# A change to a kernel

A Trainium2 kernel in Tile for eight cores. Each change is traced through the code before it is run; then its result is given, and at the end why.

## The inputs

From the reference program:

~~~python
kernel_name = 'mk_seq_preln_d1_jaxref_r4_01d07f'
~~~

The reference program's inputs, by name, type and shape, before any split over the cores:

~~~text
L0_attn_x: bfloat16 [16, 512, 256]
L0_attn_W_in: bfloat16 [768, 256]
L0_attn_W_out: bfloat16 [256, 384]
L0_attn_A_log: bfloat16 [384, 8]
L0_attn_B: bfloat16 [384, 8]
L0_attn_C: bfloat16 [384, 8]
L0_attn_ln_in_g: bfloat16 [256]
L0_attn_ln_in_b: bfloat16 [256]
L0_attn_ln_out_g: bfloat16 [256]
L0_attn_ln_out_b: bfloat16 [256]
L0_ffn_w1: bfloat16 [8, 1024, 256]
L0_ffn_w2: bfloat16 [8, 256, 512]
L0_ffn_router_w: bfloat16 [8, 256]
~~~

## The kernel

This version passes the check below.

~~~python
from concourse import mybir
import concourse.bass as bass
from concourse.dve_ops import TENSOR_MUL_SAT
from concourse.libnrt import PhysicalAddress
from concourse.replica_groups import get_dma_mask_from_physical, logical_to_physical_core_id
F32 = mybir.dt.float32
BF = mybir.dt.bfloat16
FH = mybir.dt.float16
U16 = mybir.dt.uint16
I32 = mybir.dt.int32
OP = mybir.AluOpType
AF = mybir.ActivationFunctionType
AX = mybir.AxisListType
D = 256
DI = 384
NG = 24
YS = 64.0
EPS = 1e-5
LN001 = -4.605170185988091
LN09 = -0.10536051565782628
TANH5 = 0.9999092042625951
def input_shard_spec():
    return {"L0_attn_x": (("core_a", "core_b", "hbm"), None, None)}
def kernel(tc, ins, outs):
    nc = tc.nc
    v, s, g, t = nc.vector, nc.scalar, nc.gpsimd, nc.tensor
    out = outs[0]
    x_d = ins["L0_attn_x"][:, :, :].flatten_outer_dims()
    with (
        tc.sbuf_pool(name="cst", bufs=1) as cp,
        tc.sbuf_pool(name="wrk", bufs=2) as wp,
        tc.psum_pool(name="ps", bufs=1) as pp,
    ):
        fctx = tc.sbuf_pool(name="front", bufs=1)
        fp = fctx.__enter__()
        keep = ("big", "every", "x2", "xb", "z2", "pos", "pw", "cnt0", "cnt1", "cnt2", "cnt3", "ixs0", "ixs1", "ixs2", "ixs3", "idb", "idh", "fin", "woutT", "gof",
                "rwT", "jr", "jm", "neghalf", "tri", "ones", "sel16", "e256", "rmp")
        def ct(shape, dt, name):
            return (cp if name in keep else fp).tile(shape, dt, name=name, tag=name)
        x = ct([128, 8, D], BF, "x")
        xv = x_d.rearrange("(c j) d -> c j d", j=8)
        nc.sync.dma_start(x[:, 0:4, :], xv[:, 0:4, :])
        nc.sync.dma_start(x[:, 4:8, :], xv[:, 4:8, :])
        winT = ct([128, 2, 768], BF, "winT")
        nc.sync.dma_start_transpose(winT[:], ins["L0_attn_W_in"][:, :])
        woutT = ct([128, 3, D], BF, "woutT")
        nc.sync.dma_start_transpose(woutT[:], ins["L0_attn_W_out"][:, :])
        big = ct([128, 5, 8192], FH, "big")
        w1v = [big[:, q, :].bitcast(BF).rearrange("p (e k f) -> p e k f", e=4, k=2) for q in (0, 2)]
        w2T = big[:, 4, :].bitcast(BF).rearrange("p (e m d) -> p e m d", e=8, m=4)
        for e in range(8):
            nc.sync.dma_start_transpose(w1v[e // 4][:, e % 4, :, :], ins["L0_ffn_w1"][e])
            nc.sync.dma_start_transpose(w2T[:, e, :, :], ins["L0_ffn_w2"][e])
        every = ct([128, 4, 8, 512], BF, "every")
        evf = every[:].rearrange("p q r f -> p (q r f)")
        g.memset(evf[:, 12288:16384], 0.0)
        g.memset(evf[:, 4608:6144], 0.0)
        def yv(q, a, n):
            return big[:, q, a : a + n]
        par = ct([16, 3, NG, 8], BF, "par")
        for i, n in enumerate(("L0_attn_A_log", "L0_attn_B", "L0_attn_C")):
            s.dma_start(par[:, i, :, :], ins[n][:, :].rearrange("(g p) d -> p g d", p=16))
        gb = ct([128, 2, 2], BF, "gb")
        for i, n in enumerate(("L0_attn_ln_in_g", "L0_attn_ln_in_b")):
            s.dma_start(gb[:, i, :], ins[n][:].rearrange("(k p) -> p k", p=128))
        rw = ct([8, D], BF, "rw")
        s.dma_start(rw[:], ins["L0_ffn_router_w"][:, :])
        gob = ct([128, 2, D], BF, "gob")
        for i, n in enumerate(("L0_attn_ln_out_g", "L0_attn_ln_out_b")):
            s.dma_start(gob[:, i, :], ins[n][:].unsqueeze(0).to_broadcast([128, D]))
        ramp = ct([128, 128], F32, "ramp")
        g.iota(ramp[:], [[1, 128]], base=0, channel_multiplier=-1, allow_small_or_imprecise_dtypes=True)
        idh = ct([128, 128], FH, "idh")
        v.tensor_scalar(idh[:], ramp[:], 0.0, None, OP.is_equal)
        idb = ct([128, 128], BF, "idb")
        v.tensor_scalar(idb[:], ramp[:], 0.0, None, OP.is_equal)
        r3 = ramp[:].rearrange("q (a b) -> q a b", b=16)
        eq = ct([128, 8, 16], F32, "eq")
        v.tensor_scalar(eq[:], r3, 0.0, None, OP.is_equal)
        dlt = ct([128, 16], F32, "dlt")
        v.tensor_reduce(dlt[:], eq[:].rearrange("q a b -> q b a"), AX.X, OP.add)
        jm = ct([128, 8], F32, "jm")
        v.tensor_reduce(jm[:], eq[:], AX.X, OP.add)
        jr = ct([128, 8], F32, "jr")
        g.iota(jr[:], [[1, 8]], base=0, channel_multiplier=0, allow_small_or_imprecise_dtypes=True)
        jj = ct([128, 8], F32, "jj")
        jcol = ct([128, 1], F32, "jcol")
        v.tensor_tensor(jj[:], jm[:], jr[:], OP.mult)
        v.tensor_reduce(jcol[:], jj[:], AX.X, OP.add)
        sg = ct([128, 8], F32, "sg")
        v.memset(sg[:], 1.0)
        v.memset(sg[:, 1::2], -1.0)
        sgp = ct([128, 1], F32, "sgp")
        v.tensor_tensor(jj[:], jm[:], sg[:], OP.mult)
        v.tensor_reduce(sgp[:], jj[:], AX.X, OP.add)
        m7 = ct([128, 1], F32, "m7")
        v.tensor_scalar(m7[:], jcol[:], -1.0, 7.0, OP.mult, OP.add)
        dj = ct([128, 8], F32, "dj")
        v.tensor_scalar(dj[:], jr[:], jcol[:], None, OP.subtract)
        msg = ct([128, 8], F32, "msg")
        v.tensor_scalar(msg[:], dj[:], 0.0, sgp[:], OP.is_ge, OP.mult)
        v.tensor_tensor(msg[:], msg[:], sg[:], OP.mult)
        v.tensor_scalar(dj[:], dj[:], 0.0, None, OP.max)
        jp1 = ct([128, 8], F32, "jp1")
        v.tensor_scalar(jp1[:], jr[:], 1.0, None, OP.add)
        tri = ct([128, 128], BF, "tri")
        v.tensor_scalar(tri[:], ramp[:], 0.0, None, OP.is_gt)
        ones = ct([128, 128], BF, "ones")
        v.memset(ones[:], 1.0)
        sel16 = ct([128, 128], F32, "sel16")
        v.tensor_copy(sel16[:].rearrange("c (a b) -> c a b", b=16), dlt[:].unsqueeze(1).to_broadcast([128, 8, 16]))
        e256 = ct([128, 8], F32, "e256")
        v.tensor_scalar(e256[:], jr[:], 256.0, -1.0, OP.mult, OP.add)
        rmp = ct([128, 256], FH, "rmp")
        g.iota(rmp[:], [[1, 256]], base=0, channel_multiplier=0, allow_small_or_imprecise_dtypes=True)
        sel = ct([16, 128], BF, "sel")
        v.tensor_copy(sel[:].rearrange("p (j q) -> p j q", q=16), idb[0:16, 0:16].unsqueeze(1).to_broadcast([16, 8, 16]))
        pA = pp.tile([128, 512], F32, name="pA", tag="g0")
        pB = pp.tile([128, 512], F32, name="pB", tag="g1")
        pf = par[:].rearrange("p i g d -> p (i g d)")
        t.matmul(pA[:, 0:384], sel[:], pf[:, 0:384], start=True, stop=True)
        t.matmul(pB[:, 0:192], sel[:], pf[:, 384:576], start=True, stop=True)
        lnd = ct([128, NG, 8], F32, "lnd")
        v.tensor_scalar(lnd[:].rearrange("q g d -> q (g d)"), pA[:, 0:192], LN001, 0.0, OP.max, OP.min)
        v.tensor_scalar(lnd[:], lnd[:], LN09, None, OP.add)
        bw = ct([128, NG, 8], F32, "bw")
        wv = ct([128, NG, 8], F32, "wv")
        s.activation(bw[:].rearrange("q g d -> q (g d)"), pA[:, 192:384], AF.Copy, scale=0.1 * YS)
        v.tensor_tensor(wv[:].rearrange("q g d -> q (g d)"), bw[:].rearrange("q g d -> q (g d)"), pB[:, 0:192], OP.mult)
        def dmul(eng, dst, vals, msk):
            eng.tensor_tensor(
                dst.rearrange("q g (a p) -> q (g a) p", p=16),
                vals[:].rearrange("q g a -> q (g a)").unsqueeze(2).to_broadcast([128, NG * 8, 16]),
                msk[:].unsqueeze(1).to_broadcast([128, NG * 8, 16]),
                OP.mult,
            )
        dltL = ct([128, 16], F32, "dltL")
        v.tensor_scalar(dltL[:], dlt[:], sgp[:], -1.0, OP.mult, OP.mult)
        eL = ct([128, NG, 8], F32, "eL")
        s.activation(eL[:], lnd[:], AF.Exp, scale=m7[:])
        Lm = yv(1, 0, 3072).rearrange("p (g c) -> p g c", g=NG)
        dmul(g, Lm, eL, dltL)
        tmp = ct([128, NG, 8], F32, "tmp")
        lnds = ct([128, NG], F32, "lnds")
        wds = ct([128, NG], F32, "wds")
        jmb = jm[:].unsqueeze(1).to_broadcast([128, NG, 8])
        v.tensor_tensor(tmp[:], lnd[:], jmb, OP.mult)
        v.tensor_reduce(lnds[:], tmp[:], AX.X, OP.add)
        v.tensor_tensor(tmp[:], wv[:], jmb, OP.mult)
        v.tensor_reduce(wds[:], tmp[:], AX.X, OP.add)
        e3 = ct([128, NG, 8], F32, "e3")
        v.tensor_tensor(e3[:], lnds[:].unsqueeze(2).to_broadcast([128, NG, 8]), jp1[:].unsqueeze(1).to_broadcast([128, NG, 8]), OP.mult)
        s.activation(e3[:], e3[:], AF.Exp)
        d8 = ct([128, NG], F32, "d8")
        v.tensor_copy(d8[:], e3[:, :, 7])
        D8 = evf[:, 0:3072].bitcast(FH).rearrange("p (g c) -> p g c", g=NG)
        s.activation(D8, d8[:].unsqueeze(2).to_broadcast([128, NG, 128]), AF.Copy)
        v.memset(D8.rearrange("q g (b c) -> q g b c", b=2)[:, :, :, 0], 0.0)
        v.tensor_tensor(e3[:], e3[:], wds[:].unsqueeze(2).to_broadcast([128, NG, 8]), OP.mult)
        sgn = ct([128, 8], F32, "sgn")
        v.tensor_scalar(sgn[:], sg[:], -1.0, None, OP.mult)
        v.tensor_tensor(e3[:], e3[:], sgn[:].unsqueeze(1).to_broadcast([128, NG, 8]), OP.mult)
        W3 = yv(1, 3072, 3072).rearrange("p (g c) -> p g c", g=NG)
        dmul(g, W3, e3, dlt)
        eK = evf[:, 3072:4608].bitcast(FH).rearrange("p (a f) -> p a f", a=8)
        for a in range(8):
            s.activation(eK[:, a, :], lnd[:].rearrange("q g d -> q (g d)"), AF.Exp, scale=dj[:, a : a + 1])
        v.tensor_tensor(eK[:], eK[:], wv[:].rearrange("q g d -> q (g d)").unsqueeze(1).to_broadcast([128, 8, NG * 8]), OP.mult)
        kv = ct([128, 8, NG], F32, "kv")
        v.tensor_reduce(kv[:], eK[:].rearrange("q a (g d) -> q a g d", d=8), AX.X, OP.add)
        kv2 = ct([128, NG, 8], F32, "kv2")
        v.tensor_tensor(kv2[:], kv[:].rearrange("q a g -> q g a"), msg[:].unsqueeze(1).to_broadcast([128, NG, 8]), OP.mult)
        Km = yv(3, 0, 3072).rearrange("p (g c) -> p g c", g=NG)
        dmul(v, Km, kv2, dlt)
        pR = pp.tile([128, 2, 8], BF, name="pR", tag="u0")
        rwT = ct([128, 2, 8], BF, "rwT")
        for k in range(2):
            t.transpose(pR[:, k, :], rw[:, k * 128 : (k + 1) * 128], idb[0:8, 0:8])
        v.tensor_copy(rwT[:], pR[:])
        gbf = ct([128, 2, 2], F32, "gbf")
        v.tensor_copy(gbf[:], gb[:])
        xb = ct([128, 8, D], F32, "xb")
        g.tensor_tensor(xb[:], x[:], gob[:, 1, :].unsqueeze(1).to_broadcast([128, 8, D]), OP.add)
        gof = ct([128, D], F32, "gof")
        v.tensor_copy(gof[:], gob[:, 0, :])
        neghalf = ct([128, 8], F32, "neghalf")
        v.memset(neghalf[:], -0.5)
        st1 = ct([128, 8, 6], F32, "st1")
        mv1 = ct([128, 8, 2], F32, "mv1")
        for j in range(8):
            v.bn_stats(st1[:, j, :], x[:, j, :])
            v.bn_aggr(mv1[:, j, :], st1[:, j, :])
        vv = ct([128, 8], F32, "vv")
        v.tensor_scalar(vv[:], mv1[:, :, 1], 1.0 + EPS, EPS * EPS, OP.mult, OP.add)
        r1 = ct([128, 8], F32, "r1")
        g.tensor_tensor(r1[:], vv[:], neghalf[:], OP.pow)
        nm1 = ct([128, 8], F32, "nm1")
        v.scalar_tensor_tensor(nm1[:], mv1[:, :, 0], -1.0, r1[:], OP.mult, OP.mult)
        xh = yv(3, 6144, 2048).rearrange("p (j d) -> p j d", j=8)
        for j in range(8):
            v.tensor_scalar(xh[:, j, :], x[:, j, :], r1[:, j : j + 1], nm1[:, j : j + 1], OP.mult, OP.add)
        xnT = yv(1, 6144, 2048).rearrange("p (k j c) -> p k j c", k=2, j=8)
        for k in range(2):
            for h in range(2):
                pT = pp.tile([128, 4, 128], FH, name="pT", tag="dy"[(h + k) % 2])
                for jj4 in range(4):
                    t.transpose(pT[:, jj4, :], xh[:, 4 * h + jj4, k * 128 : (k + 1) * 128], idh[:])
                o = xnT[:, k, 4 * h : 4 * h + 4, :]
                if h == 0:
                    s.activation(o, pT[:], AF.Identity, scale=gbf[:, 0, k : k + 1], bias=gbf[:, 1, k : k + 1])
                else:
                    v.tensor_scalar(o, pT[:], gbf[:, 0, k : k + 1], gbf[:, 1, k : k + 1], OP.mult, OP.add)
        X = evf[:, 6144:9216].bitcast(FH).rearrange("p (g j c) -> p g j c", g=NG, j=8)
        T = evf[:, 9216:12288].bitcast(FH).rearrange("p (g j c) -> p g j c", g=NG, j=8)
        for j in range(8):
            pX = pp.tile([128, 512], F32, name="pX", tag="g%d" % (j % 2))
            pG = pp.tile([128, 512], F32, name="pG", tag="u%d" % (j % 2))
            for k in range(2):
                t.matmul(pX[:, 0:384], xnT[:, k, j, :], winT[:, k, 0:384], start=(k == 0), stop=(k == 1))
            for k in range(2):
                t.matmul(pG[:, 0:384], xnT[:, k, j, :], winT[:, k, 384:768], start=(k == 0), stop=(k == 1))
            v.tensor_scalar(X[:, :, j, :], pX[:, 0:384].rearrange("c (g p) -> c g p", p=16), 5.0, -5.0, OP.min, OP.max)
            s.activation(T[:, :, j, :], pG[:, 0:384].rearrange("c (g p) -> c g p", p=16), AF.Tanh)
        Tf = T[:].rearrange("c g j p -> c (g j p)")
        for h in range(2):
            v.tensor_scalar(Tf[:, h * 1536 : h * 1536 + 1536], Tf[:, h * 1536 : h * 1536 + 1536], TANH5, -TANH5, OP.min, OP.max)
        xT = yv(3, 3072, 3072).rearrange("p (g c) -> p g c", g=NG)
        for q in range(3):
            pT2 = pp.tile([128, 8, 128], FH, name="pT2", tag="dy"[q % 2])
            for gg in range(8):
                t.transpose(pT2[:, gg, :], X[:, q * 8 + gg, :, :].rearrange("c j p -> c (j p)"), idh[:])
            o = xT[:, q * 8 : q * 8 + 8, :]
            i = pT2
            for half in range(2):
                if half == 0:
                    s.activation(o[:, 0:4], i[:, 0:4], AF.Copy)
                else:
                    v.tensor_copy(o[:, 4:8], i[:, 4:8])
        Z = ct([128, 8, NG, 16], FH, "Z")
        for q in range(6):
            pu = pp.tile([128, 512], F32, name="pu", tag="g%d" % (q % 2))
            for gg in range(4):
                gi = q * 4 + gg
                t.matmul(pu[:, gg * 128 : gg * 128 + 128], Lm[:, gi, :], xT[:, gi, :], start=True, stop=True)
            S = wp.tile([128, 513], FH, name="S", tag="S")
            v.tensor_tensor_scan(
                S[:, 1:513],
                D8[:, q * 4 : q * 4 + 4, :].rearrange("q g c -> q (g c)"),
                pu[:], 0.0, OP.mult, OP.add,
            )
            v.memset(S[:, 0:512].rearrange("q (a c) -> q a c", c=64)[:, :, 0], 0.0)
            py = pp.tile([128, 512], F32, name="py", tag="u%d" % (q % 2))
            for gg in range(4):
                gi = q * 4 + gg
                t.matmul(py[:, gg * 128 : gg * 128 + 128], xT[:, gi, :], Km[:, gi, :], start=True, stop=False)
                t.matmul(py[:, gg * 128 : gg * 128 + 128], S[:, gg * 128 : gg * 128 + 128], W3[:, gi, :], start=False, stop=True)
            yc = wp.tile([128, 512], FH, name="yc", tag="yc")
            v.tensor_scalar(yc[:], py[:], 5.0 * YS, -5.0 * YS, OP.min, OP.max)
            v.tensor_tensor(
                Z[:, :, q * 4 : q * 4 + 4, :].rearrange("c j g p -> c g j p"),
                yc[:].rearrange("c (g j p) -> c g j p", g=4, j=8),
                T[:, q * 4 : q * 4 + 4, :, :],
                OP.mult,
            )
        x2 = xb
        z2 = ct([128, 8, D], FH, "z2")
        pos = ct([128, 8, 8], F32, "pos")
        pw = ct([128, 8, 2], F32, "pw")
        cnt = [ct([1, 8], I32, "cnt%d" % h) for h in range(4)]
        ixs = [ct([128, 33], U16, "ixs%d" % h) for h in range(4)]
        for h in range(4):
            v.memset(ixs[h][:, 32:33], 0)
        def wt(shape, dt, name):
            return wp.tile(shape, dt, name=name, tag=name)
        def bc(ap, shape):
            return ap.to_broadcast(shape)
        def attn_out(h):
            js = [2 * h, 2 * h + 1]
            oc = wt([128, 2, D], F32, "oc")
            po = pp.tile([128, 2, D], F32, name="po", tag="a1")
            for i, j in enumerate(js):
                pz = pp.tile([128, 3, 128], FH, name="pz", tag="a0")
                for k in range(3):
                    t.transpose(pz[:, k, :], Z[:, j, 8 * k : 8 * k + 8, :].rearrange("c g p -> c (g p)"), idh[:])
                zT = wt([128, 3, 128], FH, "zT")
                s.activation(zT[:], pz[:], AF.Copy)
                for k in range(3):
                    t.matmul(po[:, i, :], zT[:, k, :], woutT[:, k, :], start=(k == 0), stop=(k == 2))
            v.tensor_scalar(oc[:], po[:], 5.0 * YS, -5.0 * YS, OP.min, OP.max)
            st = wt([128, 2, 6], F32, "st")
            mv = wt([128, 2, 2], F32, "mv")
            for i in range(2):
                v.bn_stats(st[:, i, :], oc[:, i, :])
                v.bn_aggr(mv[:, i, :], st[:, i, :])
            va = wt([128, 2], F32, "va")
            v.tensor_scalar(va[:], mv[:, :, 1], EPS * YS * YS, None, OP.add)
            ro = wt([128, 2], F32, "ro")
            g.tensor_tensor(ro[:], va[:], neghalf[:, 0:2], OP.pow)
            st2 = wt([128, 2, 6], F32, "st2")
            mv2 = wt([128, 2, 2], F32, "mv2")
            for i, j in enumerate(js):
                v.scalar_tensor_tensor(oc[:, i, :], oc[:, i, :], mv[:, i, 0:1], gof[:], OP.subtract, OP.mult)
            for i, j in enumerate(js):
                v.scalar_tensor_tensor(x2[:, j, :], oc[:, i, :], ro[:, i : i + 1], xb[:, j, :], OP.mult, OP.add)
                v.bn_stats(st2[:, i, :], x2[:, j, :])
                v.bn_aggr(mv2[:, i, :], st2[:, i, :])
            va2 = wt([128, 2], F32, "va2")
            v.tensor_scalar(va2[:], mv2[:, :, 1], EPS, None, OP.add)
            r2 = wt([128, 2], F32, "r2")
            g.tensor_tensor(r2[:], va2[:], neghalf[:, 0:2], OP.pow)
            nm2 = wt([128, 2], F32, "nm2")
            v.scalar_tensor_tensor(nm2[:], mv2[:, :, 0], -1.0, r2[:], OP.mult, OP.mult)
            lg = wt([128, 2, 8], F32, "lg")
            pz2 = pp.tile([128, 2, 2, 128], FH, name="pz2", tag="a0")
            for i, j in enumerate(js):
                s.activation(z2[:, j, :], x2[:, j, :], AF.Identity, scale=r2[:, i : i + 1], bias=nm2[:, i : i + 1])
                for k in range(2):
                    t.transpose(pz2[:, i, k, :], z2[:, j, k * 128 : k * 128 + 128], idh[:])
            z2T = wt([128, 2, 2, 128], FH, "z2T")
            s.activation(z2T[:], pz2[:], AF.Copy)
            pl = pp.tile([128, 2, 8], F32, name="pl", tag="a1")
            for i in range(2):
                for k in range(2):
                    t.matmul(pl[:, i, :], z2T[:, i, k, :], rwT[:, k, :], start=(k == 0), stop=(k == 1))
            v.tensor_copy(lg[:], pl[:])
            mx = wt([128, 2, 8], F32, "mx")
            mi = wt([128, 2, 8], U16, "mi")
            for i in range(2):
                v.max(mx[:, i, :], lg[:, i, :])
                v.max_index(mi[:, i, :], mx[:, i, :], lg[:, i, :])
            mk = wt([128, 2, 2, 8], F32, "mk")
            mif = wt([128, 2, 2], F32, "mif")
            v.tensor_copy(mif[:], mi[:, :, 0:2].rearrange("c j k -> c k j"))
            v.tensor_tensor(
                mk[:].rearrange("c k j e -> c (k j) e"), jr[:].unsqueeze(1).to_broadcast([128, 4, 8]),
                mif[:].rearrange("c k j -> c (k j)").unsqueeze(2).to_broadcast([128, 4, 8]), OP.is_equal,
            )
            msk = wt([128, 2, 8], BF, "msk")
            v.tensor_tensor(msk[:], mk[:, 0], mk[:, 1], OP.add)
            pp1 = pp.tile([128, 24], F32, name="pp1", tag="a0")
            for i in range(2):
                t.matmul(pp1[:, 16:24], ones[:], msk[:, i, :], start=(i == 0), stop=(i == 1))
            t.matmul(pp1[:, 0:8], tri[:], msk[:, 0, :], start=True, stop=True)
            t.matmul(pp1[:, 8:16], ones[:], msk[:, 0, :], start=True, stop=False)
            t.matmul(pp1[:, 8:16], tri[:], msk[:, 1, :], start=False, stop=True)
            v.tensor_scalar(cnt[h][:], pp1[0:1, 16:24], 1.0, None, OP.max)
            pr = wt([128, 2, 8], F32, "pr")
            ph = pos[:, 2 * h : 2 * h + 2, :].rearrange("c j e -> c (j e)")
            v.scalar_tensor_tensor(ph, pp1[:, 0:16], 1.0, msk[:].rearrange("c j e -> c (j e)"), OP.add, OP.mult)
            v.tensor_tensor(pr[:], pos[:, 2 * h : 2 * h + 2, :], e256[:].unsqueeze(1).to_broadcast([128, 2, 8]), OP.add)
            v.tensor_scalar(ph, ph, -1.0, None, OP.add)
            ix = wt([128, 4], F32, "ix")
            v.tensor_tensor(mk[:], mk[:], pr[:].unsqueeze(1).to_broadcast([128, 2, 2, 8]), OP.mult)
            v.tensor_reduce(ix[:], mk[:].rearrange("c k j e -> c (k j) e"), AX.X, OP.add)
            ixm = wt([128, 4, 8], F32, "ixm")
            v.tensor_tensor(
                ixm[:], ix[:].unsqueeze(2).to_broadcast([128, 4, 8]), jm[:].unsqueeze(1).to_broadcast([128, 4, 8]), OP.mult,
            )
            pi = pp.tile([128, 32], F32, name="pi", tag="a1")
            t.matmul(pi[:], sel16[:], ixm[:].rearrange("c a m -> c (a m)"), start=True, stop=True)
            v.tensor_copy(ixs[h][:, 0:32], pi[:])
            dl = wt([128, 2, 8], F32, "dl")
            v.tensor_tensor(dl[:], mx[:], bc(mx[:, :, 0:1], [128, 2, 8]), OP.subtract)
            th = wt([128, 2, 8], F32, "th")
            s.activation(th[:], dl[:], AF.Tanh, scale=0.5)
            den = wt([128, 2, 8], F32, "den")
            v.tensor_scalar(den[:], th[:], -1.0, 1.0, OP.mult, OP.add)
            v.reciprocal(den[:], den[:])
            ex = wt([128, 2, 8], F32, "ex")
            v.scalar_tensor_tensor(ex[:], th[:], 1.0, den[:], OP.add, OP.mult)
            sm = wt([128, 2], F32, "sm")
            v.tensor_reduce(sm[:], ex[:], AX.X, OP.add)
            v.reciprocal(sm[:], sm[:])
            v.tensor_tensor(pw[:, 2 * h : 2 * h + 2, :], ex[:, :, 0:2], sm[:].unsqueeze(2).to_broadcast([128, 2, 2]), OP.mult)
        fin = cp.tile([128, 8, D], BF, name="fin")
        ET = mybir.EngineType
        def moe(h):
            Yq = big[:, 1 + 2 * (h % 2), 0:4096]
            Y = Yq.rearrange("p (e n q) -> p e q n", e=8, q=2)
            why = "counts of 256 tokens, at least 1"
            sh = {}
            for eng, et, pats in ((t, ET.PE, 1), (v, ET.DVE, 3), (s, ET.Activation, 3)):
                _, n = nc.values_load_multi_w_load_instructions(
                    cnt[h][0:1, :], engines=[et], min_val=1, max_val=256, skip_runtime_bounds_check_because=why
                )
                for e in range(8):
                    regs = [eng.shape_register(3 * e + q) for q in range(pats)]
                    one = (1, n[e])
                    if eng is t:
                        shp = [[one]]
                    elif eng is v:
                        shp = [[one], [one, (256, 2)], [one, (264, 2)]]
                    else:
                        shp = [[one, (256, 2)], [one, (264, 2)], [(2, n[e]), (1, 2)]]
                    eng.move_shape(regs, shp)
                    sh[et, e] = regs
            zds = {}
            def disp(e):
                oh = wp.tile([128, 2, 256], BF, name="oh", tag="oh")
                r = sh[ET.DVE, e][0]
                for i in range(2):
                    v.tensor_scalar(
                        oh[:, i, :].shape_from_register(r), rmp[:].shape_from_register(r),
                        pos[:, 2 * h + i, e : e + 1], None, OP.is_equal,
                    )
                pd = pp.tile([128, 2, 256], F32, name="pd", tag="d")
                r = sh[ET.PE, e][0]
                for k in range(2):
                    for i in range(2):
                        t.matmul(
                            pd[:, k, :].shape_from_register(r), z2[:, 2 * h + i, k * 128 : k * 128 + 128],
                            oh[:, i, :].shape_from_register(r), start=(i == 0), stop=(i == 1),
                        )
                zd = wp.tile([128, 2, 256], BF, name="zd", tag="zd")
                r = sh[ET.Activation, e][0]
                s.activation(zd[:].shape_from_register(r), pd[:].shape_from_register(r), AF.Copy)
                zds[e] = zd
            def w2(e, a1s):
                py = pp.tile([128, 2, 256], F32, name="py", tag="y")
                r = sh[ET.PE, e][0]
                for hh in range(2):
                    for m in range(4):
                        t.matmul(
                            py[:, hh, :].shape_from_register(r), w2T[:, e, m, hh * 128 : hh * 128 + 128],
                            a1s[m // 2][:, m % 2, :].shape_from_register(r), start=(m == 0), stop=(m == 3),
                        )
                r = sh[ET.Activation, e]
                s.activation(Y[:, e].shape_from_register(r[2]), py[:].shape_from_register(r[0]), AF.Copy)
            disp(0)
            pend = None
            for e in range(8):
                if e < 7:
                    disp(e + 1)
                zd = zds[e]
                r = sh[ET.PE, e][0]
                ra = sh[ET.Activation, e]
                rd = sh[ET.DVE, e]
                a1s = []
                for mm in range(2):
                    pg = pp.tile([128, 2, 256], F32, name="pg", tag="g%d" % mm)
                    pu = pp.tile([128, 2, 256], F32, name="pu", tag="u%d" % mm)
                    for p_, off in ((pg, 0), (pu, 512)):
                        for m2 in range(2):
                            o = off + (2 * mm + m2) * 128
                            for k in range(2):
                                t.matmul(
                                    p_[:, m2, :].shape_from_register(r), w1v[e // 4][:, e % 4, k, o : o + 128],
                                    zd[:, k, :].shape_from_register(r), start=(k == 0), stop=(k == 1),
                                )
                    si = wp.tile([128, 2, 264], FH, name="si", tag="si")
                    s.activation(si[:, :, 0:256].shape_from_register(ra[1]), pg[:].shape_from_register(ra[0]), AF.Silu)
                    a1 = wp.tile([128, 2, 256], BF, name="a1", tag="a1%d" % mm)
                    v.custom_op(
                        TENSOR_MUL_SAT, out=a1[:].shape_from_register(rd[1]), in0=pu[:].shape_from_register(rd[1]),
                        in1=si[:, :, 0:256].shape_from_register(rd[2]), s0=3.0e38, s1=-3.0e38,
                    )
                    a1s.append(a1)
                if pend:
                    w2(*pend)
                pend = (e, a1s)
            w2(*pend)
            G = wt([128, 516], F32, "G")
            g.indirect_copy(G[:], Yq.bitcast(F32), ixs[h][:], i_know_this_is_slow=True)
            Gh = G[:].bitcast(FH).rearrange("p (n q) -> p n q", q=2)
            for i in range(2):
                j = 2 * h + i
                pc = pp.tile([128, 2, 2, 128], F32, name="pc", tag="a%d" % i)
                for k in range(2):
                    for hh in range(2):
                        o = k * 256 + i * 128
                        t.matmul(pc[:, k, hh, :], Gh[:, o : o + 128, hh], idh[:], start=True, stop=True)
                f1 = wt([128, D], F32, "f1")
                v.scalar_tensor_tensor(f1[:], pc[:, 0].rearrange("c a b -> c (a b)"), pw[:, j, 0:1], x2[:, j, :], OP.mult, OP.add)
                v.scalar_tensor_tensor(fin[:, j, :], pc[:, 1].rearrange("c a b -> c (a b)"), pw[:, j, 1:2], f1[:], OP.mult, OP.add)
            send(h)
        def send(h):
            mine = fin[:, 2 * h : 2 * h + 2, :].rearrange("c j d -> c (j d)")
            if h == 0:
                cc.wait_entry_barrier(synchronizes=[fin[:]])
            for arm in tc.SwitchCoreId([ET.Pool], n=128):
                rank = arm.logical % 8
                root = arm.logical - rank
                me, dst = [logical_to_physical_core_id(q) for q in (arm.logical, root)]
                pa = PhysicalAddress.from_phys(dst)
                if rank:
                    cc.remote_dma(
                        every[:, h, rank, :], mine, remote_sem=cc.sems[h], pid=pa.pnc, routing_id=pa.rid,
                        dma_engine_mask=get_dma_mask_from_physical(me, dst),
                    )
                else:
                    n = sum(get_dma_mask_from_physical(logical_to_physical_core_id(root + q), dst).bit_count() for q in range(1, 8))
                    cc.wait_inc(cc.sems[h], n, acquire=[every[:, h, 1:8, :]])
            ov = out[:, :, :].flatten_outer_dims().rearrange("(r c j) d -> c r j d", r=8, j=8)[:, :, 2 * h : 2 * h + 2, :]
            nc.sync.dma_start(out=ov[:, 0], in_=mine.rearrange("c (j d) -> c j d", j=2))
            nc.sync.dma_start(out=ov[:, 1:8], in_=every[:, h, 1:8, :].rearrange("c r (j d) -> c r j d", j=2))
        with tc.collective(replica_groups=[list(range(8))], shared_outs=[every[:]], sems=4) as cc:
            attn_out(0)
            attn_out(1)
            moe(0)
            attn_out(2)
            moe(1)
            attn_out(3)
            moe(2)
            moe(3)
        fctx.__exit__(None, None, None)
~~~

## The check

Each version is built for the chip and then run in the instruction-level simulator with its race detector on. The run must end, and the outputs must be finite and agree with the reference within bounds. A version can fail by a data race, a semaphore race, a deadlock, NaN or inf, wrong values, a read of memory that it has not written, or a refusal by the build. The simulator fills memory that was never written with NaN and refuses most reads of bytes that still belong to an earlier tile. Tile gives a tile its slot at its first write; tiles of one tag take their slots in the order in which the code first writes them, while other ready work may be reordered; a deadlock over slots is found when the kernel is built.

## Change 1, to the kernel above

~~~diff
--- before.py
+++ after.py
@@ -266,7 +266,7 @@
         z2 = ct([128, 8, D], FH, "z2")
         pos = ct([128, 8, 8], F32, "pos")
         pw = ct([128, 8, 2], F32, "pw")
-        cnt = [ct([1, 8], I32, "cnt%d" % h) for h in range(4)]
+        cnt = [ct([1, 16], I32, "cnt%d" % h) for h in range(2)]
         ixs = [ct([128, 33], U16, "ixs%d" % h) for h in range(4)]
         for h in range(4):
             v.memset(ixs[h][:, 32:33], 0)
@@ -277,9 +277,9 @@
         def attn_out(h):
             js = [2 * h, 2 * h + 1]
             oc = wt([128, 2, D], F32, "oc")
-            po = pp.tile([128, 2, D], F32, name="po", tag="a1")
+            po = pp.tile([128, 2, D], F32, name="po", tag="gu"[h % 2] + "0")
             for i, j in enumerate(js):
-                pz = pp.tile([128, 3, 128], FH, name="pz", tag="a0")
+                pz = pp.tile([128, 3, 128], FH, name="pz", tag="a%d" % (j % 2))
                 for k in range(3):
                     t.transpose(pz[:, k, :], Z[:, j, 8 * k : 8 * k + 8, :].rearrange("c g p -> c (g p)"), idh[:])
                 zT = wt([128, 3, 128], FH, "zT")
@@ -298,10 +298,14 @@
             g.tensor_tensor(ro[:], va[:], neghalf[:, 0:2], OP.pow)
             st2 = wt([128, 2, 6], F32, "st2")
             mv2 = wt([128, 2, 2], F32, "mv2")
+            nm = wt([128, 2], F32, "nm")
+            v.scalar_tensor_tensor(nm[:], mv[:, :, 0], -1.0, ro[:], OP.mult, OP.mult)
+            for i in range(2):
+                s.activation(oc[:, i, :], oc[:, i, :], AF.Identity, scale=ro[:, i : i + 1], bias=nm[:, i : i + 1])
+            g.tensor_tensor(oc[:], oc[:], gof[:].unsqueeze(1).to_broadcast([128, 2, D]), OP.mult)
+            x2h = x2[:, 2 * h : 2 * h + 2, :]
+            v.tensor_tensor(x2h, oc[:], x2h, OP.add)
             for i, j in enumerate(js):
-                v.scalar_tensor_tensor(oc[:, i, :], oc[:, i, :], mv[:, i, 0:1], gof[:], OP.subtract, OP.mult)
-            for i, j in enumerate(js):
-                v.scalar_tensor_tensor(x2[:, j, :], oc[:, i, :], ro[:, i : i + 1], xb[:, j, :], OP.mult, OP.add)
                 v.bn_stats(st2[:, i, :], x2[:, j, :])
                 v.bn_aggr(mv2[:, i, :], st2[:, i, :])
             va2 = wt([128, 2], F32, "va2")
@@ -310,158 +314,171 @@
             g.tensor_tensor(r2[:], va2[:], neghalf[:, 0:2], OP.pow)
             nm2 = wt([128, 2], F32, "nm2")
             v.scalar_tensor_tensor(nm2[:], mv2[:, :, 0], -1.0, r2[:], OP.mult, OP.mult)
-            lg = wt([128, 2, 8], F32, "lg")
-            pz2 = pp.tile([128, 2, 2, 128], FH, name="pz2", tag="a0")
+            pz2 = pp.tile([128, 2, 2, 128], FH, name="pz2", tag="dy"[h % 2])
             for i, j in enumerate(js):
                 s.activation(z2[:, j, :], x2[:, j, :], AF.Identity, scale=r2[:, i : i + 1], bias=nm2[:, i : i + 1])
                 for k in range(2):
                     t.transpose(pz2[:, i, k, :], z2[:, j, k * 128 : k * 128 + 128], idh[:])
             z2T = wt([128, 2, 2, 128], FH, "z2T")
             s.activation(z2T[:], pz2[:], AF.Copy)
-            pl = pp.tile([128, 2, 8], F32, name="pl", tag="a1")
+            if h % 2 == 0:
+                pl_[0] = pp.tile([128, 4, 8], F32, name="pl", tag="gu"[(h // 2) % 2] + "1")
             for i in range(2):
                 for k in range(2):
-                    t.matmul(pl[:, i, :], z2T[:, i, k, :], rwT[:, k, :], start=(k == 0), stop=(k == 1))
-            v.tensor_copy(lg[:], pl[:])
-            mx = wt([128, 2, 8], F32, "mx")
-            mi = wt([128, 2, 8], U16, "mi")
-            for i in range(2):
+                    t.matmul(pl_[0][:, 2 * (h % 2) + i, :], z2T[:, i, k, :], rwT[:, k, :], start=(k == 0), stop=(k == 1))
+        pl_ = [None]
+        def router(q):
+            lg = wt([128, 4, 8], F32, "lg")
+            v.tensor_copy(lg[:], pl_[0][:])
+            mx = wt([128, 4, 8], F32, "mx")
+            mi = wt([128, 4, 8], U16, "mi")
+            for i in range(4):
                 v.max(mx[:, i, :], lg[:, i, :])
                 v.max_index(mi[:, i, :], mx[:, i, :], lg[:, i, :])
-            mk = wt([128, 2, 2, 8], F32, "mk")
-            mif = wt([128, 2, 2], F32, "mif")
+            mk = wt([128, 2, 4, 8], F32, "mk")
+            mif = wt([128, 2, 4], F32, "mif")
             v.tensor_copy(mif[:], mi[:, :, 0:2].rearrange("c j k -> c k j"))
             v.tensor_tensor(
-                mk[:].rearrange("c k j e -> c (k j) e"), jr[:].unsqueeze(1).to_broadcast([128, 4, 8]),
-                mif[:].rearrange("c k j -> c (k j)").unsqueeze(2).to_broadcast([128, 4, 8]), OP.is_equal,
+                mk[:].rearrange("c k j e -> c (k j) e"), jr[:].unsqueeze(1).to_broadcast([128, 8, 8]),
+                mif[:].rearrange("c k j -> c (k j)").unsqueeze(2).to_broadcast([128, 8, 8]), OP.is_equal,
             )
-            msk = wt([128, 2, 8], BF, "msk")
+            msk = wt([128, 4, 8], BF, "msk")
             v.tensor_tensor(msk[:], mk[:, 0], mk[:, 1], OP.add)
-            pp1 = pp.tile([128, 24], F32, name="pp1", tag="a0")
+            m4 = msk[:].rearrange("c (h i) e -> c h i e", i=2)
+            pp1 = pp.tile([128, 48], F32, name="pp1", tag="a0")
+            rk = pp1[:, 0:32].rearrange("c (h i e) -> c h i e", h=2, i=2)
             for i in range(2):
-                t.matmul(pp1[:, 16:24], ones[:], msk[:, i, :], start=(i == 0), stop=(i == 1))
-            t.matmul(pp1[:, 0:8], tri[:], msk[:, 0, :], start=True, stop=True)
-            t.matmul(pp1[:, 8:16], ones[:], msk[:, 0, :], start=True, stop=False)
-            t.matmul(pp1[:, 8:16], tri[:], msk[:, 1, :], start=False, stop=True)
-            v.tensor_scalar(cnt[h][:], pp1[0:1, 16:24], 1.0, None, OP.max)
-            pr = wt([128, 2, 8], F32, "pr")
-            ph = pos[:, 2 * h : 2 * h + 2, :].rearrange("c j e -> c (j e)")
-            v.scalar_tensor_tensor(ph, pp1[:, 0:16], 1.0, msk[:].rearrange("c j e -> c (j e)"), OP.add, OP.mult)
-            v.tensor_tensor(pr[:], pos[:, 2 * h : 2 * h + 2, :], e256[:].unsqueeze(1).to_broadcast([128, 2, 8]), OP.add)
-            v.tensor_scalar(ph, ph, -1.0, None, OP.add)
-            ix = wt([128, 4], F32, "ix")
-            v.tensor_tensor(mk[:], mk[:], pr[:].unsqueeze(1).to_broadcast([128, 2, 2, 8]), OP.mult)
-            v.tensor_reduce(ix[:], mk[:].rearrange("c k j e -> c (k j) e"), AX.X, OP.add)
-            ixm = wt([128, 4, 8], F32, "ixm")
+                t.matmul(pp1[:, 32:48].rearrange("c (h e) -> c h e", h=2), ones[:], m4[:, :, i, :], start=(i == 0), stop=(i == 1))
+            t.matmul(rk[:, :, 0, :], tri[:], m4[:, :, 0, :], start=True, stop=True)
+            t.matmul(rk[:, :, 1, :], ones[:], m4[:, :, 0, :], start=True, stop=False)
+            t.matmul(rk[:, :, 1, :], tri[:], m4[:, :, 1, :], start=False, stop=True)
+            v.tensor_scalar(cnt[q][:], pp1[0:1, 32:48], 1.0, None, OP.max)
+            pr = wt([128, 4, 8], F32, "pr")
+            p4 = pos[:, 4 * q : 4 * q + 4, :]
+            ph = p4.rearrange("c j e -> c (j e)")
+            v.scalar_tensor_tensor(pr[:].rearrange("c j e -> c (j e)"), pp1[:, 0:32], 1.0, msk[:].rearrange("c j e -> c (j e)"), OP.add, OP.mult)
+            v.tensor_scalar(ph, pr[:].rearrange("c j e -> c (j e)"), -1.0, None, OP.add)
+            v.tensor_tensor(pr[:], pr[:], e256[:].unsqueeze(1).to_broadcast([128, 4, 8]), OP.add)
+            ix = wt([128, 2, 4], F32, "ix")
+            v.tensor_tensor(mk[:], mk[:], pr[:].unsqueeze(1).to_broadcast([128, 2, 4, 8]), OP.mult)
+            v.tensor_reduce(ix[:].rearrange("c k j -> c (k j)"), mk[:].rearrange("c k j e -> c (k j) e"), AX.X, OP.add)
+            ixm = wt([128, 8, 8], F32, "ixm")
             v.tensor_tensor(
-                ixm[:], ix[:].unsqueeze(2).to_broadcast([128, 4, 8]), jm[:].unsqueeze(1).to_broadcast([128, 4, 8]), OP.mult,
+                ixm[:], ix[:].rearrange("c k j -> c (k j)").unsqueeze(2).to_broadcast([128, 8, 8]),
+                jm[:].unsqueeze(1).to_broadcast([128, 8, 8]), OP.mult,
             )
-            pi = pp.tile([128, 32], F32, name="pi", tag="a1")
-            t.matmul(pi[:], sel16[:], ixm[:].rearrange("c a m -> c (a m)"), start=True, stop=True)
-            v.tensor_copy(ixs[h][:, 0:32], pi[:])
-            dl = wt([128, 2, 8], F32, "dl")
-            v.tensor_tensor(dl[:], mx[:], bc(mx[:, :, 0:1], [128, 2, 8]), OP.subtract)
-            th = wt([128, 2, 8], F32, "th")
+            pi = pp.tile([128, 2, 2, 16], F32, name="pi", tag="a1")
+            t.matmul(pi[:].rearrange("c k h m -> c (k h m)"), sel16[:], ixm[:].rearrange("c a m -> c (a m)"), start=True, stop=True)
+            for hh in range(2):
+                v.tensor_copy(ixs[2 * q + hh][:, 0:32].rearrange("c (k m) -> c k m", k=2), pi[:, :, hh, :])
+            dl = wt([128, 4, 8], F32, "dl")
+            v.tensor_tensor(dl[:], mx[:], bc(mx[:, :, 0:1], [128, 4, 8]), OP.subtract)
+            th = wt([128, 4, 8], F32, "th")
             s.activation(th[:], dl[:], AF.Tanh, scale=0.5)
-            den = wt([128, 2, 8], F32, "den")
+            den = wt([128, 4, 8], F32, "den")
             v.tensor_scalar(den[:], th[:], -1.0, 1.0, OP.mult, OP.add)
             v.reciprocal(den[:], den[:])
-            ex = wt([128, 2, 8], F32, "ex")
-            v.scalar_tensor_tensor(ex[:], th[:], 1.0, den[:], OP.add, OP.mult)
-            sm = wt([128, 2], F32, "sm")
+            ex = wt([128, 4, 8], F32, "ex")
+            v.tensor_scalar(ex[:], th[:], 1.0, None, OP.add)
+            v.tensor_tensor(ex[:], ex[:], den[:], OP.mult)
+            sm = wt([128, 4], F32, "sm")
             v.tensor_reduce(sm[:], ex[:], AX.X, OP.add)
             v.reciprocal(sm[:], sm[:])
-            v.tensor_tensor(pw[:, 2 * h : 2 * h + 2, :], ex[:, :, 0:2], sm[:].unsqueeze(2).to_broadcast([128, 2, 2]), OP.mult)
+            v.tensor_tensor(pw[:, 4 * q : 4 * q + 4, :], ex[:, :, 0:2], sm[:].unsqueeze(2).to_broadcast([128, 4, 2]), OP.mult)
         fin = cp.tile([128, 8, D], BF, name="fin")
         ET = mybir.EngineType
-        def moe(h):
-            Yq = big[:, 1 + 2 * (h % 2), 0:4096]
-            Y = Yq.rearrange("p (e n q) -> p e q n", e=8, q=2)
-            why = "counts of 256 tokens, at least 1"
-            sh = {}
-            for eng, et, pats in ((t, ET.PE, 1), (v, ET.DVE, 3), (s, ET.Activation, 3)):
-                _, n = nc.values_load_multi_w_load_instructions(
-                    cnt[h][0:1, :], engines=[et], min_val=1, max_val=256, skip_runtime_bounds_check_because=why
+        why = "counts of 256 tokens, at least 1"
+        sh = {}
+        engs = ((t, ET.PE), (v, ET.DVE), (s, ET.Activation))
+        nv = {}
+        def counts(h):
+            for eng, et in engs:
+                _, nv[et, h] = nc.values_load_multi_w_load_instructions(
+                    cnt[h // 2][0:1, 8 * (h % 2) : 8 * (h % 2) + 8], engines=[et], min_val=1, max_val=256,
+                    skip_runtime_bounds_check_because=why,
                 )
-                for e in range(8):
-                    regs = [eng.shape_register(3 * e + q) for q in range(pats)]
-                    one = (1, n[e])
-                    if eng is t:
-                        shp = [[one]]
-                    elif eng is v:
-                        shp = [[one], [one, (256, 2)], [one, (264, 2)]]
-                    else:
-                        shp = [[one, (256, 2)], [one, (264, 2)], [(2, n[e]), (1, 2)]]
-                    eng.move_shape(regs, shp)
-                    sh[et, e] = regs
-            zds = {}
-            def disp(e):
-                oh = wp.tile([128, 2, 256], BF, name="oh", tag="oh")
-                r = sh[ET.DVE, e][0]
+        def shapes(h, e):
+            for eng, et in engs:
+                one = (1, nv[et, h][e])
+                if eng is t:
+                    shp = [[one]]
+                elif eng is v:
+                    shp = [[one], [one, (256, 2)], [one, (264, 2)]]
+                else:
+                    shp = [[one, (256, 2)], [one, (264, 2)], [(2, nv[et, h][e]), (1, 2)]]
+                sh[et, h, e] = [eng.shape_register(3 * e + q) for q in range(len(shp))]
+                eng.move_shape(sh[et, h, e], shp)
+        def Yq(h):
+            return big[:, 1 + 2 * (h % 2), 0:4096]
+        ohs, zds, a1s = {}, {}, {}
+        def onehot(h, e):
+            if e == 0:
+                counts(h)
+            shapes(h, e)
+            oh = wp.tile([128, 2, 256], BF, name="oh", tag="oh%d" % (e % 2))
+            r = sh[ET.DVE, h, e][0]
+            for i in range(2):
+                v.tensor_scalar(
+                    oh[:, i, :].shape_from_register(r), rmp[:].shape_from_register(r),
+                    pos[:, 2 * h + i, e : e + 1], None, OP.is_equal,
+                )
+            ohs[h, e] = oh
+        def disp(h, e):
+            pd = pp.tile([128, 2, 256], F32, name="pd", tag="d")
+            r = sh[ET.PE, h, e][0]
+            oh = ohs[h, e]
+            for k in range(2):
                 for i in range(2):
-                    v.tensor_scalar(
-                        oh[:, i, :].shape_from_register(r), rmp[:].shape_from_register(r),
-                        pos[:, 2 * h + i, e : e + 1], None, OP.is_equal,
+                    t.matmul(
+                        pd[:, k, :].shape_from_register(r), z2[:, 2 * h + i, k * 128 : k * 128 + 128],
+                        oh[:, i, :].shape_from_register(r), start=(i == 0), stop=(i == 1),
                     )
-                pd = pp.tile([128, 2, 256], F32, name="pd", tag="d")
-                r = sh[ET.PE, e][0]
-                for k in range(2):
-                    for i in range(2):
-                        t.matmul(
-                            pd[:, k, :].shape_from_register(r), z2[:, 2 * h + i, k * 128 : k * 128 + 128],
-                            oh[:, i, :].shape_from_register(r), start=(i == 0), stop=(i == 1),
-                        )
-                zd = wp.tile([128, 2, 256], BF, name="zd", tag="zd")
-                r = sh[ET.Activation, e][0]
-                s.activation(zd[:].shape_from_register(r), pd[:].shape_from_register(r), AF.Copy)
-                zds[e] = zd
-            def w2(e, a1s):
-                py = pp.tile([128, 2, 256], F32, name="py", tag="y")
-                r = sh[ET.PE, e][0]
-                for hh in range(2):
-                    for m in range(4):
-                        t.matmul(
-                            py[:, hh, :].shape_from_register(r), w2T[:, e, m, hh * 128 : hh * 128 + 128],
-                            a1s[m // 2][:, m % 2, :].shape_from_register(r), start=(m == 0), stop=(m == 3),
-                        )
-                r = sh[ET.Activation, e]
-                s.activation(Y[:, e].shape_from_register(r[2]), py[:].shape_from_register(r[0]), AF.Copy)
-            disp(0)
-            pend = None
-            for e in range(8):
-                if e < 7:
-                    disp(e + 1)
-                zd = zds[e]
-                r = sh[ET.PE, e][0]
-                ra = sh[ET.Activation, e]
-                rd = sh[ET.DVE, e]
-                a1s = []
-                for mm in range(2):
-                    pg = pp.tile([128, 2, 256], F32, name="pg", tag="g%d" % mm)
-                    pu = pp.tile([128, 2, 256], F32, name="pu", tag="u%d" % mm)
-                    for p_, off in ((pg, 0), (pu, 512)):
-                        for m2 in range(2):
-                            o = off + (2 * mm + m2) * 128
-                            for k in range(2):
-                                t.matmul(
-                                    p_[:, m2, :].shape_from_register(r), w1v[e // 4][:, e % 4, k, o : o + 128],
-                                    zd[:, k, :].shape_from_register(r), start=(k == 0), stop=(k == 1),
-                                )
-                    si = wp.tile([128, 2, 264], FH, name="si", tag="si")
-                    s.activation(si[:, :, 0:256].shape_from_register(ra[1]), pg[:].shape_from_register(ra[0]), AF.Silu)
-                    a1 = wp.tile([128, 2, 256], BF, name="a1", tag="a1%d" % mm)
-                    v.custom_op(
-                        TENSOR_MUL_SAT, out=a1[:].shape_from_register(rd[1]), in0=pu[:].shape_from_register(rd[1]),
-                        in1=si[:, :, 0:256].shape_from_register(rd[2]), s0=3.0e38, s1=-3.0e38,
+            zd = wp.tile([128, 2, 256], BF, name="zd", tag="zd")
+            r = sh[ET.Activation, h, e][0]
+            s.activation(zd[:].shape_from_register(r), pd[:].shape_from_register(r), AF.Copy)
+            zds[h, e] = zd
+        def w1(h, e):
+            zd = zds[h, e]
+            r = sh[ET.PE, h, e][0]
+            ra = sh[ET.Activation, h, e]
+            rd = sh[ET.DVE, h, e]
+            for mm in range(2):
+                pg = pp.tile([128, 2, 256], F32, name="pg", tag="g%d" % mm)
+                pu = pp.tile([128, 2, 256], F32, name="pu", tag="u%d" % mm)
+                for p_, off in ((pg, 0), (pu, 512)):
+                    for m2 in range(2):
+                        o = off + (2 * mm + m2) * 128
+                        for k in range(2):
+                            t.matmul(
+                                p_[:, m2, :].shape_from_register(r), w1v[e // 4][:, e % 4, k, o : o + 128],
+                                zd[:, k, :].shape_from_register(r), start=(k == 0), stop=(k == 1),
+                            )
+                si = wp.tile([128, 2, 264], FH, name="si", tag="si")
+                s.activation(si[:, :, 0:256].shape_from_register(ra[1]), pg[:].shape_from_register(ra[0]), AF.Silu)
+                a1 = wp.tile([128, 2, 256], BF, name="a1", tag="a1%d" % mm)
+                v.custom_op(
+                    TENSOR_MUL_SAT, out=a1[:].shape_from_register(rd[1]), in0=pu[:].shape_from_register(rd[1]),
+                    in1=si[:, :, 0:256].shape_from_register(rd[2]), s0=3.0e38, s1=-3.0e38,
+                )
+                a1s[h, e, mm] = a1
+        def w2(h, e):
+            py = pp.tile([128, 2, 256], F32, name="py", tag="y")
+            r = sh[ET.PE, h, e][0]
+            for hh in range(2):
+                for m in range(4):
+                    t.matmul(
+                        py[:, hh, :].shape_from_register(r), w2T[:, e, m, hh * 128 : hh * 128 + 128],
+                        a1s[h, e, m // 2][:, m % 2, :].shape_from_register(r), start=(m == 0), stop=(m == 3),
                     )
-                    a1s.append(a1)
-                if pend:
-                    w2(*pend)
-                pend = (e, a1s)
-            w2(*pend)
-            G = wt([128, 516], F32, "G")
-            g.indirect_copy(G[:], Yq.bitcast(F32), ixs[h][:], i_know_this_is_slow=True)
-            Gh = G[:].bitcast(FH).rearrange("p (n q) -> p n q", q=2)
+            r = sh[ET.Activation, h, e]
+            Y = Yq(h).rearrange("p (e n q) -> p e q n", e=8, q=2)
+            s.activation(Y[:, e].shape_from_register(r[2]), py[:].shape_from_register(r[0]), AF.Copy)
+        Gs = {}
+        def gather(h):
+            Gs[h] = wt([128, 516], F32, "G")
+            g.indirect_copy(Gs[h][:], Yq(h).bitcast(F32), ixs[h][:], i_know_this_is_slow=True)
+        def combine(h):
+            Gh = Gs[h][:].bitcast(FH).rearrange("p (n q) -> p n q", q=2)
             for i in range(2):
                 j = 2 * h + i
                 pc = pp.tile([128, 2, 2, 128], F32, name="pc", tag="a%d" % i)
@@ -472,7 +489,28 @@
                 f1 = wt([128, D], F32, "f1")
                 v.scalar_tensor_tensor(f1[:], pc[:, 0].rearrange("c a b -> c (a b)"), pw[:, j, 0:1], x2[:, j, :], OP.mult, OP.add)
                 v.scalar_tensor_tensor(fin[:, j, :], pc[:, 1].rearrange("c a b -> c (a b)"), pw[:, j, 1:2], f1[:], OP.mult, OP.add)
-            send(h)
+        def moe():
+            seq = [(h, e) for h in range(4) for e in range(8)]
+            onehot(*seq[0])
+            disp(*seq[0])
+            onehot(*seq[1])
+            for i, (h, e) in enumerate(seq):
+                if i + 1 < 32:
+                    disp(*seq[i + 1])
+                w1(h, e)
+                if i:
+                    w2(*seq[i - 1])
+                if h and e == 0:
+                    gather(h - 1)
+                if h and e == 5:
+                    combine(h - 1)
+                    send(h - 1)
+                if i + 2 < 32:
+                    onehot(*seq[i + 2])
+            w2(3, 7)
+            gather(3)
+            combine(3)
+            send(3)
         def send(h):
             mine = fin[:, 2 * h : 2 * h + 2, :].rearrange("c j d -> c (j d)")
             if h == 0:
@@ -494,12 +532,10 @@
             nc.sync.dma_start(out=ov[:, 0], in_=mine.rearrange("c (j d) -> c j d", j=2))
             nc.sync.dma_start(out=ov[:, 1:8], in_=every[:, h, 1:8, :].rearrange("c r (j d) -> c r j d", j=2))
         with tc.collective(replica_groups=[list(range(8))], shared_outs=[every[:]], sems=4) as cc:
-            attn_out(0)
-            attn_out(1)
-            moe(0)
-            attn_out(2)
-            moe(1)
-            attn_out(3)
-            moe(2)
-            moe(3)
+            for q in range(2):
+                attn_out(2 * q)
+                attn_out(2 * q + 1)
+                router(q)
+            with tc.manual_schedule(engines={ET.PE, ET.Activation, ET.DVE}):
+                moe()
         fctx.__exit__(None, None, None)
~~~

### Trace

1. The hunks in order.
 - `cnt` becomes two `[1, 16]` I32 tiles.
 - `po` moves to banks g0/u0 and `pz` to a0/a1.
 - The out-norm becomes an ACT affine, a Pool multiply and a DVE add into `x2h`.
 - `pz2` moves to banks d/y, and `pl` becomes `[128, 4, 8]` in g1/u1, filled by two `attn_out` calls.
 - `router(q)` handles four token blocks, with `pp1` `[128, 48]` in a0 and `pi` in a1.
 - `moe` is split into `counts`, `shapes`, `onehot`, `disp`, `w1`, `w2`, `gather` and `combine`. The tag `oh` splits into oh0/oh1, and shape registers are set per expert.
 - The driver runs one 32-step pipeline under `tc.manual_schedule` for PE, ACT and DVE, with the sends inside.

2. `cnt`: `v.tensor_scalar(cnt[q][:], pp1[0:1, 32:48], 1.0, None, OP.max)` writes 16 counts. Columns 32:48 are viewed as (h e), so half hh occupies 8·hh to 8·hh+8. `cnt[h // 2][0:1, 8 * (h % 2) : 8 * (h % 2) + 8]` for h=3 reads `cnt[1]` columns 8:16, the counts of blocks 6 and 7. "cnt0" and "cnt1" are still in `keep`. The indices agree.

3. Out-norm. The old value was (oc−mean)·gof·ro + xb. The new one is ro·oc − mean·ro, then ·gof, then + x2h, with `x2 = xb`. These are the same number. `nm` is written from `mv` and `ro` before the activation uses it as bias. The Pool instruction reads `oc` and `gof`, both SBUF F32, so the Trainium skill's PSUM page (GpSimd cannot access PSUM) is not violated. `bn_stats` reads `x2` after the add. All of these are tile accesses that carry dependencies. Closed.

4. `pl`. h=0 allocates in g1 and writes rows 0,1; h=1 writes rows 2,3. Does the `start=True` of rows 2,3 damage rows 0,1? The PSUM page says that `first_mm` clears bits over the bank and leaves data in place. Each row pair's k=0 and k=1 are adjacent on PE, and rows 0,1 are complete by then. `lg` then reads all four rows, all written. h=2 uses u1. The tags g1 and u1 have no other user until `w1`, whose first write follows the `lg` copy in code. The cell `pl_` is bound before the first call.

5. PSUM slots before the pipeline. `po`: g0, u0, g0, u0. `pz`: j=0 a0, j=1 a1, and so on. `pz2`: d, y, d, y. `pp1` takes a0 after block 3's predecessor in a0 (j=2) has been copied to `zT`; `pi` takes a1 after j=3. attn_out(2)'s `pz` follows the reads of `pp1`. No tile needs a tag held by one whose last reader comes later in code. No cycle here.

6. `router` arithmetic. `m4[:, :, i, :]` is `[128, 2, 8]` and the outputs `rk[:, :, 0, :]` have the same shape. In `pp1`, the group at 32:48 finishes, then rk0 starts and stops, then rk1 starts and accumulates. No group is interrupted by another's start in that order, and all of them become ready on the one `msk`. `pr` is (rank+1)·msk; `ph` is that minus 1; `pr` then adds 256e−1. For a chosen expert the index is 256e+rank, as before.

7. Index layout. `ixm` has a = k·4+j, so a column of `pi` is 32k+8j+m. With j = 2hh+i this is 32k+16hh+8i+m, which is the view (k, h, 16). The copy into `ixs[2 * q + hh]` puts 16k+8i+m, equal to the old (2k+i)·8+m. `combine` uses o = 256k+128i, and the 16-row interleave is unchanged. Column 32 still comes from the memset. The softmax is (th+1)/(1−th), normalised, so unchanged.

8. Space. Kept tiles come to about 137,000 bytes, dominated by `big` 81,920 and `every` 32,768; the front pool is about 25,000. The work pool per buffer: large tiles about 15,200 with both `oh` tags, small ones about 2,100; doubled, about 35,000. The sum is near 197,000, against roughly 212,992 usable by the SBUF page. The gap exceeds 5 KiB.

9. Shape registers. `shapes(h, e)` sets `3 * e + q`. Could (h+1, e) overwrite a register still in use? It is set in step 8(h+1)+e−2 = 8h+e+6. The last use of (h, e) is `w2(h, e)` in step 8h+e+1. First trip: onehot(0,0) and onehot(0,1) set theirs before the loop, and onehot(0,2) at the end of step 0, ahead of disp(0,2) in step 1. At the boundary, onehot(1,0) runs in step 6, calls `counts(1)`, and disp(1,0) is in step 7. The values of h=0 are last used by shapes(0,7) in step 5. The dictionary keys carry h, so no stale entry is taken. With the three engines kept in code order, each move precedes its use.

10. Pipeline slots, assuming code order on PE, ACT and DVE.
 - `zd` (two slots): disp(2) in step 1 takes zd0, last read by w1(0) in step 0.
 - `a10`/`a11` (two each): w1(2) in step 2 takes the slot of expert 0, read by w2(0) in step 1.
 - oh0: expert 4 takes expert 0's slot after disp(0).
 - g/u banks: w1(i+1) writes after the Silu and the multiply of w1(i). `pd` and `py` are each copied immediately.
 - The last trip: step 31 has no disp, runs w1(3,7), w2(3,6); then w2(3,7) and gather(3).
 Every release precedes the reuse in one linear order, so no slot cycle forms.

11. `Yq`. Gather(0) at step 8 follows w2(0,7), which is called in the same step. Writes of half 2 into the same `big[:, 1]` begin in step 17, after gather(0) in code; both are accesses of `big`, so the write waits. Half 1 uses `big[:, 3]`, disjoint. Indices stay below the counts, and index 0 is always written since counts are at least 1. `G` has two slots; gather(2) at step 24 takes G0, read by combine(0) at step 13.

12. Sends. send(0) comes at step 13 after combine(0) wrote `fin` rows 0,1; `synchronizes=[fin[:]]` remains on h=0. On the root, Pool waits for `cc.sems[0]`, then reaches gather(1). Could that stall everyone? The other ranks' sends need only their own gather and combine and the entry barrier, not the root's later work. Sems remain one per h, and `every[:, h, 1:8, :]` is acquired before the sync DMA. The front end itself last read its data in `every` before the collective. Pool control flow now sits inside `manual_schedule`, whose engine set leaves Pool out; how the builder treats that is not printed.

13. Weighing: values, slots, banks, registers and the cross-core waits all close. The riskiest new access is the per-expert rewriting of shape registers, closed by `sh[et, h, e]` and by the five-step gap between `w2(h, e)` and the next `move_shape`. What remains open is the builder's view of `SwitchCoreId` inside the manual block. The forecast is a pass.

Verdict before the run: it passes the check (chance of passing: 80 in 100).

### Result

The version passed the check.

## Why change 1 passed

A near version read memory that it had not written, or went out of bounds:

~~~text
concourse.bass_interp.WorkerFailure: Worker process crashed during simulation: 1 (exit code 1), 2 (exit code 1), 3 (exit code 1), 4 (exit code 1), 5 (exit code 1), 6 (exit code 1), 7 (exit code 1), 8 (exit code 1)
Worker 1 raised RuntimeError: Attempt to read data for psum tensor pg_1686 (id: 104) accessed memory that's potentially conflicting with
- po_724 (line 280, id: 50)
- pg_1419 (line 442, id: 98)
~~~

From that version to this one (the hunks that bear on the fault; one other is left out):

~~~diff
--- before.py
+++ after.py
@@ -390,26 +390,30 @@
         why = "counts of 256 tokens, at least 1"
         sh = {}
-        def shapes(h):
-            for eng, et, pats in ((t, ET.PE, 1), (v, ET.DVE, 3), (s, ET.Activation, 3)):
-                _, n = nc.values_load_multi_w_load_instructions(
+        engs = ((t, ET.PE), (v, ET.DVE), (s, ET.Activation))
+        nv = {}
+        def counts(h):
+            for eng, et in engs:
+                _, nv[et, h] = nc.values_load_multi_w_load_instructions(
                     cnt[h // 2][0:1, 8 * (h % 2) : 8 * (h % 2) + 8], engines=[et], min_val=1, max_val=256,
                     skip_runtime_bounds_check_because=why,
                 )
-                for e in range(8):
-                    base = 8 * h + e if eng is t else 3 * e + 8 * 0
-                    regs = [eng.shape_register(base + q) for q in range(pats)]
-                    one = (1, n[e])
-                    if eng is t:
-                        shp = [[one]]
-                    elif eng is v:
-                        shp = [[one], [one, (256, 2)], [one, (264, 2)]]
-                    else:
-                        shp = [[one, (256, 2)], [one, (264, 2)], [(2, n[e]), (1, 2)]]
-                    eng.move_shape(regs, shp)
-                    sh[et, h, e] = regs
+        def shapes(h, e):
+            for eng, et in engs:
+                one = (1, nv[et, h][e])
+                if eng is t:
+                    shp = [[one]]
+                elif eng is v:
+                    shp = [[one], [one, (256, 2)], [one, (264, 2)]]
+                else:
+                    shp = [[one, (256, 2)], [one, (264, 2)], [(2, nv[et, h][e]), (1, 2)]]
+                sh[et, h, e] = [eng.shape_register(3 * e + q) for q in range(len(shp))]
+                eng.move_shape(sh[et, h, e], shp)
         def Yq(h):
             return big[:, 1 + 2 * (h % 2), 0:4096]
         ohs, zds, a1s = {}, {}, {}
         def onehot(h, e):
+            if e == 0:
+                counts(h)
+            shapes(h, e)
             oh = wp.tile([128, 2, 256], BF, name="oh", tag="oh%d" % (e % 2))
             r = sh[ET.DVE, h, e][0]
@@ -503,9 +506,5 @@
                     combine(h - 1)
                     send(h - 1)
-                if e == 6 and h < 3:
-                    pass
                 if i + 2 < 32:
-                    if seq[i + 2][1] == 0:
-                        shapes(seq[i + 2][0])
                     onehot(*seq[i + 2])
             w2(3, 7)
~~~

The easiest place to break was the shape registers, which every half reuses. ACT and DVE name them `3 * e + q`, with no h in the number.

In the near version `shapes(seq[i + 2][0])` ran at step 8h+6 and rewrote those two engines' registers for all eight experts. `w1(h, 7)`, `w2(h, 6)` and `w2(h, 7)` had not yet been issued. PE used `8 * h + e`, so its matmuls kept the old count. The `AF.Silu` and `TENSOR_MUL_SAT` that followed took half h+1's count. Where that count is larger, the read goes past the columns written into the new tile. The message shows such a read: `pg_1686` conflicting with `po_724` and `pg_1419`, earlier tiles. The message names no instruction, but the only reader of a `pg` tile is the Silu, and expert 7 is the only one whose `w1` runs after the rewrite. The ids agree: counting the PSUM tiles from 1 in code order, 50 is the `po` of `attn_out(2)`, and 98 and 104 are the first `pg` of experts 6 and 7 of half 0, all three with tag g0.

Here `shapes(h, e)` moves one expert's registers per call, from `onehot(h, e)`. The set for (h+1, e) comes at the end of step 8h+e+6, and the last use of (h, e) is in step 8h+e+1. On each engine, kept in code order by `tc.manual_schedule`, the producer's and reader's counts therefore agree.

The deciding rule is that a pattern takes the register's value at its place in the engine's stream. It follows from the code, and the message fits it.

On a chip. No chip run of this version is shown, and a pass in the simulator leaves that open.

The trace in hindsight. Step 9 decided it, and its recount holds: 8h+e+6 against 8h+e+1, a gap of five steps.

Step 12 has one false statement: "On the root, Pool waits for `cc.sems[0]`, then reaches gather(1)". `cc.wait_inc` is called without `block_collective=True`, so it only declares the count and holds no engine. Later accesses to the acquired `every[:, h, 1:8, :]`, here the output DMA, wait for it. The conclusion of no stall stands all the more.

Steps 12 and 13 left open how the builder treats `SwitchCoreId` in a manual block that omits Pool. The pass settles that it builds and runs in the simulator. Step 10 assumed code order from the `manual_schedule` name.

To carry over. When a pipeline crosses a batch boundary and shape registers are reused, compare the step that rewrites each register with the last step that uses it, per engine, and check that producer and reader of a tile take the same count.
